# A change to a kernel

A Trainium2 kernel in raw Bass. Each change is traced through the code before it is run; then its result is given, and at the end why.

## The kernel

This version passes the check below. Parts that the changes do not touch are left out, as marked.

~~~python
from contextlib import ExitStack
import concourse.bacc as _bacc
import concourse.mybir as _mybir
import numpy as np
from concourse.bass_utils import run_bass_kernel_spmd as _run
def build(nc, A, out):
    import concourse.bass as bass
    from concourse import mybir
    ALU = mybir.AluOpType
    ACT = mybir.ActivationFunctionType
    AX = mybir.AxisListType
    F32 = mybir.dt.float32
    U32 = mybir.dt.uint32
    F16 = mybir.dt.float16
    P = 128
    E = 128
    B = A["x"].shape[1]
    T = 128
    GB = 4
# ... lines 20 to 22 left out
    DH = E // H
# ... lines 24 to 31 left out
    with ExitStack() as ctx:
        def sb(name, shape, dt=F32):
            return ctx.enter_context(nc.sbuf_tensor(name, shape, dt))
        def sem(name):
            return ctx.enter_context(nc.semaphore(name))
        ps = ctx.enter_context(nc.psum_tensor("bank", [P, 8, 512], F32))
        banks = [ps[:, i, :] for i in range(8)]
        X = sb("X", [P, B, E])
# ... lines 40 to 47 left out
        ident = sb("ident", [P, P])
# ... lines 49 to 51 left out
        C = A["ctxT"].shape[2]
        NH = 16
        DX = E // NH
        QD = 4
        NQ = NH // QD
        KV = DX + 1
        cwq = sb("cwq", [P, E])
# ... lines 59 to 65 stand in the diff
        thr, mult = sb("thr", [P, 1]), sb("mult", [P, 1])
# ... lines 67 to 86 stand in the diff
        aT = sb("aT", [P, E])
        r2 = [sb(f"r2{p}", [P, E]) for p in range(2)]
        st2 = sb("st2", [P, 6])
# ... lines 90 to 96 stand in the diff
        NI = I // P
        N_TOK = B * T
        CAP = N_TOK + P
        LAST = NE * CAP
        NT = N_TOK * TOP // P + NE
# ... lines 102 to 105 left out
        QUAD = 4
# ... lines 107 to 111 left out
        WROW = I + NI * E + NI + E
        xs = nc.dram_tensor("xs", [LAST + P, ROW], F32).ap()
        ys = nc.dram_tensor("ys", [N_TOK * TOP, E], F32).ap()
        rw = sb("rw", [P, NE])
        rb = sb("rb", [P, NE])
        xrow = [sb(f"xrow{p}", [P, TOP, E + 4]) for p in range(4)]
        x2Tb = sb("x2Tb", [P, T])
# ... lines 119 to 131 stand in the diff
        gsum, grec = sb("gsum", [P, B]), sb("grec", [P, B])
        iotaE, baseE = sb("iotaE", [P, NE]), sb("baseE", [P, NE])
        upper16 = sb("upper16", [P, P], F16)
# ... lines 135 to 151 left out
        AT = [passing(f"AT{p}", [P, H, GB, T]) for p in range(2)]
# ... lines 153 to 164 left out
        FB = 2
        NF = B // FB
        YB = UNROLL
# ... lines 168 to 178 left out
        wall = expert_part("wall", [P, NE, WROW])
# ... lines 180 to 187 left out
        def s(name):
            if name not in S:
                S[name] = sem(name)
            return S[name]
        def pause(eng):
            eng.sem_inc(s("waits_over"), 1)
        block = ctx.enter_context(nc.Block())
        first_dma = {"wq": wq, "g1T": g1T, "g2": g2, "wv": wv}
        late_dma = {"wo": wo, "norm_w": norm_w}
        cross_dma = {"cwq": cwq, "cwqT": cwqT, "cwkvT": cwkvT, "cwcT": cwcT, "rw": rw, "rb": rb}
# ... lines 198 to 210 stand in the diff
        def weigh_rows(eng, f):
            y4 = yin[f % YB][:, :, :].rearrange("p c (k e) -> p c k e", k=TOP)
            share = gates[:, FB * f:FB * f + FB, :].unsqueeze(3).to_broadcast([P, FB, TOP, E])
            eng.wait_ge(s(f"rows_in{f % YB}"), 16 * (NT // UNROLL + 1 + f // YB) + 16)
            return eng.tensor_tensor(y4, y4, share, ALU.mult)
        def free(eng, name, n):
            if not (isinstance(n, int) and n < 1):
                eng.wait_ge(s(name), n)
# ... lines 219 to 228 left out
        def _(sp):
# ... lines 230 to 234 left out
            sp.dma_start(xTg[1][:, :], A["xT"][:, GC:2 * GC]).then_inc(s("xT_in1"), 16)
            for name, t in late_dma.items():
                sp.dma_start(t[:, :], A[name]).then_inc(s("late_in"), 16)
            sp.dma_start(X[:, :, :], A["x"]).then_inc(s("x_in"), 16)
            for name, t in cross_dma.items():
                sp.dma_start(t[:, :], A[name]).then_inc(s("cross_w_in"), 16)
# ... lines 241 to 274 stand in the diff
            sp.wait_ge(s("pads0"), 16 * (NE // 2 + 1))
            sp.wait_ge(s("pads1"), 16 * (NE // 2))
            for p in range(4):
                sp.wait_ge(s(f"scattered{p}"), 16 * TOP * (B // 4))
# ... lines 279 to 314 left out
        def _(pool):
            n = 0
            def done(ins):
                nonlocal n
                n += 1
                ins.then_inc(s("pool_setup"), 1)
                pool.wait_ge(s("pool_setup"), n)
            def keep(v, pattern, base, channel, fill=0.0, op=ALU.is_ge):
                done(pool.affine_select(out=v, in_=v, compare_op=op, fill=fill, base=base, pattern=pattern, channel_multiplier=channel))
# ... lines 324 to 346 left out
            def level_decay(g):
                free(pool, "decay_exp", 2 * g)
                for l, h in enumerate(HALVES):
# ... lines 350 to 352 left out
                    ins = pool.tensor_tensor(dlev[:, l, :].rearrange("p (n m) -> p n m", m=m), mids, anchor, ALU.subtract)
# ... lines 354 to 380 left out
            first_part_step(0)
            pool.wait_ge(s("decays"), 2 * 2)
# ... lines 383 to 394 stand in the diff
                keep(rows, [[DX, QD]], DX - 1, -1)
            done(pool.iota(iotaC[:, :], pattern=[[1, C]], base=0, channel_multiplier=0, allow_small_or_imprecise_dtypes=True))
            first_part_step(1)
            pool.wait_ge(s("decays"), 2 * 3)
            done(pool.memset(upper16[:, :], 1.0))
# ... lines 400 to 402 left out
            done(pool.iota(steps128[:, :], pattern=[[P, JT]], base=0, channel_multiplier=0, allow_small_or_imprecise_dtypes=True))
            done(pool.iota(tile_no[:, :], pattern=[[1, NL_]], base=0, channel_multiplier=0, allow_small_or_imprecise_dtypes=True))
            done(pool.memset(ones_e[:, :], 1.0))
            done(pool.memset(pad[:, 0:E], 0.0))
            done(pool.iota(pad[:, E:RW].bitcast(U32), pattern=[[1, 1]], base=NOWHERE, channel_multiplier=0))
# ... lines 408 to 439 stand in the diff
                pause(pool)
                for r in range(TOP):
                    pool.indirect_dma_start(words, bass.IndirectOffsetOnAxis(ap=slots[p][:, r:r + 1], axis=0),
                                            xrow[p][:, r, 0:RW], None).then_inc(s(f"scattered{p}"), 16)
# ... lines 444 to 451 stand in the diff
            scatter(0, B - 1)
            with pool.Fori(0, NT // UNROLL) as i:
# ... lines 454 to 462 left out
        def _(pe):
            psU, psQ, psG, psV = banks[0], banks[1], banks[2], banks[0]
            psN, psL = banks[3:5], {2: banks[5], 3: banks[6]}
            psO, psM, psY, psW = banks[7], banks[7], banks[7], banks[7]
            HP = [slice(h * DH, (h + 1) * DH) for h in range(H)]
# ... lines 468 to 475 left out
            def values1(g):
                pe.wait_ge(s("exps"), 2 * g + 1)
                for b in range(GB):
                    mm = pe.matmul(psV[:, b * E:(b + 1) * E], xTg[g % 2][:, b * T:(b + 1) * T], wv[:, :], start=True, stop=True)
                mm.then_inc(s("v_ps"), 1)
            def near_levels(g):
# ... lines 482 to 487 left out
                for n in range(2):
                    rows = slice(64 * n, 64 * n + 32)
                    for b in range(GB):
                        for h in range(H):
                            mm = pe.matmul(psN[h][rows, 256 + b * 32:256 + (b + 1) * 32], Lk[1][HP[h], b * T + 64 * n:b * T + 64 * n + 32],
# ... lines 493 to 511 left out
            def attended(g):
# ... lines 513 to 516 left out
                for b in range(GB):
                    for h in range(H):
                        mm = pe.matmul(psO[HP[h], b * T:(b + 1) * T], v[g % 2][:, b * E + h * DH:b * E + (h + 1) * DH], AT[g % 2][:, h, b, :], start=True, stop=True)
# ... lines 520 to 523 left out
            def project_out(g):
                pe.wait_ge(s("on_ready"), g + 1)
                for b in range(GB):
                    mm = pe.matmul(psY[:, b * E:(b + 1) * E], on[:, b * T:(b + 1) * T], won[:, :], start=True, stop=True)
# ... lines 528 to 537 left out
            for g in range(NG + 1):
# ... lines 539 to 551 left out
                    values1(g + 1)
                if g < NG:
# ... lines 554 to 597 stand in the diff
                pe.wait_ge(s("E_ready"), NQ * b + NQ)
                free(pe, "outT_ready", b)
                for j in range(2 * half, 2 * half + 2):
                    mm = pe.matmul(psV[32 * j:32 * j + 32, :], w9[p][:, :], Ex[p % 2][:, j, :], start=True, stop=True)
                if half:
                    mm.then_inc(s("V_ps"), 1)
# ... lines 604 to 611 stand in the diff
                pe.wait_ge(s("onehot_ready"), b + 1)
                pe.matmul(psD[:, c_n:c_n + C], ones16[:, :], onehot[p % 2][:, :], start=True, stop=True)
# ... lines 614 to 625 stand in the diff
                b, p = 4 * i + c, c % 4
                pe.wait_ge(s("at_ready"), b + 1)
                free(pe, "aT_ready", b)
                pe.transpose(psT[:, 0:E], at[p % 2][:, :], ident[:, :]).then_inc(s("aT_ps"), 1)
            def route_turn(i, c):
# ... lines 631 to 635 left out
                pe.transpose(psT[:, E:E + T], xrow[p][:, 0, 0:E], ident[:, :]).then_inc(s("x2T_ps"), 1)
            def step(i, c):
# ... lines 638 to 646 stand in the diff
                    values(i, c - 2, 1)
                if there(i, c):
                    greatest(i, c, 0)
                if there(i, c - 3):
                    turn(i, c - 3)
                if there(i, c - 1):
# ... lines 653 to 665 stand in the diff
                    logits(i, c - 1, 2)
                if there(i, c + 1):
# ... lines 668 to 683 left out
                if there(i, c - 4):
                    pe.wait_ge(s("x2T_ready"), t - 3)
                    last = pe.matmul(psD[:, c_lg:c_lg + NE], x2Tb[:, :], rw[:, :], start=True, stop=True)
                if last:
# ... lines 688 to 693 stand in the diff
            pe.matmul(psC[:, 0:NE], ones16[:, :], before[:, :], start=True, stop=True).then_inc(s("count_ps"), 1)
            psX, psH, psY3 = banks[0:2], banks[2:5], banks[5:8]
            pe.wait_ge(s("E_ready"), NQ * B)
# ... lines 697 to 702 left out
            def hidden(i, p):
# ... lines 704 to 707 left out
                for c in range(NI):
                    mm = pe.matmul(psH[p % 3][:, c * P:(c + 1) * P], wcur[p % QUAD][:, c * P:(c + 1) * P], xinT[p % 4][:, :], start=True, stop=True)
                mm.then_inc(s("hid_ps"), 1)
            def outputs(i, p):
                pe.wait_ge(s("hid_ready"), NI * (i + 1))
                pe.wait_ge(s("y_ready"), i + 1)
                for c in range(NI):
                    mm = pe.matmul(psY3[p % 3][:, 0:E], hid[p % 3][:, c, :], wcur[p % QUAD][:, I + c * E:I + (c + 1) * E], start=(c == 0), stop=(c == NI - 1))
# ... lines 716 to 725 left out
            def expert_sum(f):
# ... lines 727 to 731 left out
                for j in range(TOP):
                    mm = pe.matmul(banks[f % 4][:, 0:FB * E].rearrange("p (c e) -> p c e", c=FB), ident[:, :], yin[f % YB][:, :, j * E:(j + 1) * E],
# ... lines 734 to 741 left out
        def _(act):
# ... lines 743 to 796 left out
            def normal(g):
                act.wait_ge(s("norm_steps"), 4 * g + 4)
                for b in range(GB):
                    ins = act.activation(X[:, g * GB + b, :], r1[:, b * E:(b + 1) * E], ACT.Identity, scale=rs1[:, b:b + 1], bias=nm1[:, b:b + 1])
# ... lines 801 to 812 left out
            for g in range(NG + 1):
# ... lines 814 to 830 left out
                if g + 1 < NG:
# ... lines 832 to 838 stand in the diff
                free(act, "rs2_ready", b)
# ... lines 840 to 842 left out
            def front(i, c):
                b, p = 4 * i + c, c % 4
# ... lines 845 to 861 stand in the diff
                free(act, "V_ps", b - 1)
                act.activation(Ex[p % 2][:, j, :], psL2[j % 2][0:C, :], ACT.Exp).then_inc(s("E_ready"), 1)
# ... lines 864 to 868 left out
            def turned(i, c):
# ... lines 870 to 872 left out
                act.activation(aT[:, :], psT[:, 0:E], ACT.Copy).then_inc(s("aT_ready"), 1)
            def route(i, c):
# ... lines 875 to 877 left out
                act.activation(x2Tb[:, :], psT[:, E:E + T], ACT.Copy).then_inc(s("x2T_ready"), 1)
# ... lines 879 to 886 stand in the diff
                    values(i, c - 2)
                if there(i, c - 3):
# ... lines 889 to 898 stand in the diff
                    route(i, c - 4)
                if there(i, c - 1):
                    weights(i, c - 1, 3)
            steps(act, step)
# ... lines 903 to 948 left out
        def _(dve):
            psQ, psL, psO, psY = banks[1], {2: banks[5], 3: banks[6]}, banks[7], banks[7]
            HP = [slice(h * DH, (h + 1) * DH) for h in range(H)]
# ... lines 952 to 998 left out
            def level_take(g, l):
# ... lines 1000 to 1006 left out
                src = psL[l][:, :].rearrange("p (m n r) -> p m n r", n=nb, r=h)
# ... lines 1008 to 1010 left out
            def leaf_take(g):
# ... lines 1012 to 1014 left out
                src = ps[:, 3:5, :].rearrange("p d (b t) -> p (d b) t", t=T)
# ... lines 1016 to 1029 left out
            def moments(g):
                dve.wait_ge(s("norm_steps"), 4 * g + 1)
                for b in range(GB):
                    ins = dve.bn_stats(st1[:, b, :], r1[:, b * E:(b + 1) * E])
                ins.then_inc(s("norm_steps"), 1)
            def combined(g):
                dve.wait_ge(s("norm_steps"), 4 * g + 2)
                pause(dve)
                for b in range(GB):
                    ins = dve.bn_aggr(mv1[:, b, :], st1[:, b, :])
                ins.then_inc(s("norm_steps"), 1)
            def shift(g):
                dve.wait_ge(s("log_steps"), 4 * g + 4)
# ... lines 1043 to 1052 stand in the diff
            scan(0)
            query(0)
            dve.wait_ge(s("late_in"), 16 * len(late_dma))
            dve.tensor_scalar(won[:, :], wo[:, :], norm_w[:, 0:1], None, ALU.mult).then_inc(s("won_ready"), 1)
            dve.wait_ge(s("dve_setup"), dve_setup["zeros"])
            dve.wait_ge(s("pool_setup"), setup_steps["masks"])
            for g in range(NG + 1):
# ... lines 1060 to 1090 left out
                    shift(g - 1)
                if g + 1 < NG:
# ... lines 1093 to 1099 stand in the diff
            def normal(i, c):
                b, p, q = 4 * i + c, c % 4, i + c // 4
                dve.wait_ge(s("rs2_ready"), b + 1)
                if not (isinstance(q, int) and q < 1):
                    dve.wait_ge(s(f"x2_saved{p}"), 16 * q)
                    dve.wait_ge(s(f"scattered{p}"), 16 * TOP * q)
                dve.tensor_scalar(xrow[p][:, :, 0:E], r2[p % 2][:, :].unsqueeze(1).to_broadcast([P, TOP, E]), mv2[p % 2][:, 0:1], rs2[p % 2][:, 0:1],
                                  ALU.subtract, ALU.mult).then_inc(s("x2_ready"), 1)
                dve.tensor_copy(xrow[p][:, :, E:RW].bitcast(U32), results[:, bass.ds(b, 1), :].rearrange("p b k -> p k b")).then_inc(s("row_to"), 1)
# ... lines 1109 to 1155 stand in the diff
                    free(dve, "x2_ready", tail_n - 1)
                    xb = X[:, :, :].rearrange("p b e -> p (b e)")[:, bass.ds(tail_n * E, E)]
                    dve.tensor_tensor(r2[tail_p % 2][:, :], psD[:, c_y2:c_y2 + E], xb, ALU.add).then_inc(s("tail_steps"), 1)
                if value:
                    dve.wait_ge(s("rden_ready"), value_n + 1)
                    free(dve, "aT_ps", value_n - 1)
                    dve.tensor_tensor(at[value_p % 2][:, :].rearrange("p (j h d) -> p h j d", h=QD, d=DX), av[:, :, :, 0:DX],
                                      rden[:, :].rearrange("p (h j) -> p h j", h=QD).unsqueeze(3).to_broadcast([P, QD, NQ, DX]),
                                      ALU.mult).then_inc(s("at_ready"), 1)
                if following:
                    maxima(i, c + 1, 0)
                if place:
                    dve.wait_ge(s("before_ready"), place_n + 1)
# ... lines 1169 to 1177 stand in the diff
                if route:
                    dve.wait_ge(s("lgs_ready"), route_n + 1)
# ... lines 1180 to 1190 stand in the diff
                    dve.bn_aggr(mv2[tail_p % 2][:, :], st2[:, :]).then_inc(s("mv2_ready"), 1)
# ... lines 1192 to 1223 stand in the diff
                nonlocal chain
                chain += 1
                ins.then_inc(s("table_steps"), 1)
# ... lines 1227 to 1247 left out
            dve.wait_ge(s("top_saved"), B)
            dve.tensor_tensor(gates[:, :, :], topl[:, :, :], topl[:, :, 0:1].to_broadcast([P, B, TOP]), ALU.subtract).then_inc(s("gates0"), 1)
            dve.wait_ge(s("gates1"), 1)
            then(dve.tensor_reduce(gsum[:, :], gates[:, :, :], AX.X, ALU.add))
            then(dve.reciprocal(grec[:, :], gsum[:, :]))
# ... lines 1253 to 1259 stand in the diff
            def results_out(i, written, p):
                dve.wait_ge(s("result_ps"), i + 1)
# ... lines 1262 to 1287 left out
            def stats(f):
                dve.wait_ge(s("r3_ready"), f + 1)
                for c in range(FB):
                    ins = dve.bn_stats(st3[f % 2][:, c, :], r3[f % 4][:, c, :])
                ins.then_inc(s("st3_ready"), 1)
            def spread(f):
                dve.wait_ge(s("st3_ready"), f + 1)
                pause(dve)
                for c in range(FB):
                    ins = dve.bn_aggr(mv3[f % 4][:, c, :], st3[f % 2][:, c, :])
# ... lines 1298 to 1316 left out
    B, T, E = x.shape
# ... lines 1318 to 1332 left out
    B, T, E = np.asarray(inputs["x"]).shape
    nc = _bacc.Bacc("TRN2", target_bir_lowering=False, num_devices=1)
    A = {name: nc.dram_tensor(name + "_dram", a.shape, _mybir.dt.from_np(a.dtype), kind="ExternalInput").ap() for name, a in laid.items()}
# ... lines 1336 to 1340 left out
~~~

## The check

Each version is built for the chip and then run in the instruction-level simulator with its race detector on. The run must end, and the outputs must be finite and agree with the reference within bounds. A version can fail by a data race, a semaphore race, a deadlock, NaN or inf, wrong values, a read of memory that it has not written, or a refusal by the build. The simulator fills memory that was never written with NaN and refuses most reads of bytes that still belong to an earlier tile. The race detector takes semaphore waits and drains, with what follows from them, as order. Queue order serves between TensorE's matmuls and transposes, except in the row-tile case below; on another engine it does not order a compute instruction's write after an earlier compute instruction's read, whatever the distance. It also counts as data races, when nothing orders them, two engines on one PSUM bank and 32-partition quadrant, reads included; two matmuls from different row tiles of one tiling mode into one bank and quadrant; and two Pool instructions in which different Q7 cores both read or both write the same 16 partitions, the cores being counted from each operand's start partition. A wait on an engine's compute instruction covers its earlier compute instructions. Most reads of SBUF or PSUM bytes last written under another tensor's name are refused, padding included.

## Change 1, to the kernel above

~~~diff
--- before.py
+++ after.py
@@ -59,7 +59,6 @@
         cwqT = sb("cwqT", [P, E])
         cwkvT = sb("cwkvT", [P, 2 * DX])
         cwcT = sb("cwcT", [P, E])
-        wqs = sb("wqs", [P, NQ, 3, QD * DX])
         wks = sb("wks", [P, P // DX, DX])
         ident16, ones16 = sb("ident16", [P, P], F16), sb("ones16", [P, P], F16)
         iotaC = sb("iotaC", [P, C])
@@ -67,20 +66,21 @@
         bmask = sb("bmask", [P, QD], F16)
         x1s = [sb(f"x1s{p}", [P, E]) for p in range(4)]
         ctxs = [sb(f"ctxs{p}", [P, C]) for p in range(4)]
-        FW = E + 2 * C
+        FW = E + C
+        c_k, c_v = FW, FW + C
         Fs = [sb(f"Fs{p}", [P, FW]) for p in range(4)]
         mv9 = [sb(f"mv9{p}", [C, KV]) for p in range(4)]
         qs = [sb(f"qs{p}", [P, NQ, T], F16) for p in range(4)]
         top8 = sb("top8", [P, 8])
         idx8 = sb("idx8", [P, 8], U32)
-        idxf = sb("idxf", [P, 1])
+        qhl = [sb(f"qhl{p}", [P, 2, T], F16) for p in range(2)]
+        qtrip = nc.dram_tensor("qtrip", [4, 2, P, T], F16).ap()
         onehot = [sb(f"onehot{p}", [P, C], F16) for p in range(2)]
-        src = [sb(f"src{p}", [P, C], F16) for p in range(2)]
+        src = [sb(f"src{p}", [P, C], F16) for p in range(4)]
         bd = [sb(f"bd{p}", [P, QD, C], F16) for p in range(4)]
         w9 = [sb(f"w9{p}", [C, 32]) for p in range(4)]
-        picks = sb("picks", [P, NQ, KV])
         outT = sb("outT", [P, QD * T])
-        mx16 = [sb(f"mx16{p}", [P, NH], F16) for p in range(2)]
+        mx16 = [sb(f"mx16{p}", [P, NQ, 1 + QD], F16) for p in range(2)]
         Ex = [sb(f"Ex{p}", [C, NQ, QD * T]) for p in range(2)]
         rden = sb("rden", [P, NH])
         at = [sb(f"at{p}", [P, E]) for p in range(2)]
@@ -90,7 +90,8 @@
         mv2 = [sb(f"mv2{p}", [P, 2]) for p in range(2)]
         ln2 = sb("ln2", [P, 1])
         rs2 = [sb(f"rs2{p}", [P, 1]) for p in range(2)]
-        c_av, c_y2, c_s, c_n, c_n1, c_lg, c_rk = 0, 144, 272, 352, 430, 432, 448
+        MASK, TOPS = 96, 96 + 1 + QD
+        c_y2, c_s, c_n, c_n1, c_lg, c_rk = 0, 128, 208, 288, 290, 306
         NE = A["rw"].shape[1]
         TOP = 4
         I = A["w1"].shape[2]
@@ -119,13 +120,11 @@
         lgs = sb("lgs", [P, NE])
         rtop = sb("rtop", [P, 8])
         ridx = sb("ridx", [P, 8], U32)
-        topi = sb("topi", [P, TOP])
         onehots = sb("onehots", [P, TOP, NE])
         slotsel = sb("slotsel", [P, TOP, NE])
         chosen = sb("chosen", [P, NE], F16)
         before = sb("before", [P, NE], F16)
         slot_e = sb("slot_e", [P, NE])
-        slotf = sb("slotf", [P, TOP])
         slots = [sb(f"slots{p}", [P, TOP], U32) for p in range(4)]
         results = sb("results", [P, B, TOP], U32)
         topl, gates = (sb(n, [P, B, TOP]) for n in ("topl", "gates"))
@@ -198,13 +197,13 @@
         MASKED = -30000.0
         SCALE = float(1.0 / np.sqrt(np.float32(DX)))
         FIRST, FULL, REST = -3, 9, B - 3
-        def steps(eng, step):
+        def steps(eng, step, rest=REST):
             for c in range(FIRST, FULL):
                 step(0, c)
-            with eng.Fori(0, (REST - FULL) // 4) as i:
+            with eng.Fori(0, (rest - FULL) // 4) as i:
                 for d in range(4):
                     step(i, FULL + d)
-            for c in range(REST, B + 5):
+            for c in range(rest, B + 5):
                 step(0, c)
         def there(i, c):
             return not isinstance(i, int) or 0 <= c < B
@@ -241,34 +240,54 @@
             for g in range(2, NG):
                 sp.wait_ge(s("v_ps"), g - 1)
                 sp.dma_start(xTg[g % 2][:, :], A["xT"][:, g * GC:(g + 1) * GC]).then_inc(s(f"xT_in{g % 2}"), 16)
+            Xf = X[:, :, :].rearrange("p b e -> p (b e)")
             def fetch(b, p):
-                sp.dma_start(x1s[p][:, :], X[:, :, :].rearrange("p b e -> p (b e)")[:, bass.ds(b * E, E)]).then_inc(s(f"cross_in{p}"), 16)
+                sp.dma_start(x1s[p][:, :], Xf[:, bass.ds(b * E, E)]).then_inc(s(f"cross_in{p}"), 16)
                 sp.dma_start(ctxs[p][:, :], A["ctxT"].rearrange("b p c -> p b c")[:, bass.ds(b, 1), :]).then_inc(s(f"cross_in{p}"), 16)
-            def refetch(b, p):
+            def refetch(i, c):
+                b, p = 4 * i + c, c % 4
                 sp.wait_ge(s("F_ps"), b + 1)
                 pause(sp)
                 fetch(b + 4, p)
-            def save(b, p):
+            def save(i, c):
+                b, p = 4 * i + c, c % 4
                 sp.wait_ge(s("x2_ready"), b + 1)
                 pause(sp)
-                sp.dma_start(X[:, :, :].rearrange("p b e -> p (b e)")[:, bass.ds(b * E, E)], xrow[p][:, 0, 0:E]).then_inc(s(f"x2_saved{p}"), 16)
+                sp.dma_start(Xf[:, bass.ds(b * E, E)], xrow[p][:, 0, 0:E]).then_inc(s(f"x2_saved{p}"), 16)
+            def query_trip(i, c):
+                b, p = 4 * i + c, c % 4
+                sp.wait_ge(s("qlo_ready"), b + 1)
+                pause(sp)
+                free(sp, "L2_ps", NQ * (b - 3))
+                pause(sp)
+                sp.dma_start(qtrip[p].rearrange("k p t -> p k t"), qhl[p % 2][:, :, :]).then_inc(s("q_out"), 16)
+                sp.wait_ge(s("q_out"), 16 * b + 16)
+                pause(sp)
+                for r, kind in enumerate((0, 0, 1)):
+                    sp.dma_start(qs[p][32 * r:32 * r + 32, :, :], qtrip[p, kind].rearrange("(j q) t -> q j t", j=NQ)).then_inc(s(f"q_in{p}"), 16)
+            w1v, w2v = A["w1"].rearrange("e p i -> p e i"), A["w2"].rearrange("e (c p) d -> c p e d", p=P)
+            wall_parts = [(slice(0, I), w1v)] + [(slice(I + n * E, I + (n + 1) * E), w2v[n]) for n in range(NI)]
+            def expert_weights(n):
+                cols, view = wall_parts[n // 4]
+                e = slice(n % 4 * NE // 4, (n % 4 + 1) * NE // 4)
+                sp.dma_start(wall[:, e, cols], view[:, e, :]).then_inc(s("wall_in"), 16)
+            WALL_DMAS = 4 * (1 + NI)
             sp.wait_ge(s("x1_ready"), 1)
             for b in range(GB):
                 fetch(b, b)
             sp.wait_ge(s("x1_ready"), NG)
-            sp.dma_start(wall[:, :, 0:I], A["w1"].rearrange("e p i -> p e i")).then_inc(s("wall_in"), 16)
-            for c in range(NI):
-                sp.dma_start(wall[:, :, I + c * E:I + (c + 1) * E], A["w2"].rearrange("e (c p) d -> c p e d", p=P)[c]).then_inc(s("wall_in"), 16)
             sp.dma_start(wall[:, :, 2 * I:2 * I + NI], A["b1T"]).then_inc(s("wall_in"), 16)
             sp.dma_start(wall[:, :, 2 * I + NI:WROW], A["b2rep"]).then_inc(s("wall_in"), 16)
-            for b in range(8):
-                refetch(b, b % 4)
-            with sp.Fori(0, B // 4 - 3) as i:
-                for p in range(4):
-                    refetch(4 * i + 8 + p, p)
-                    save(4 * i + p, p)
-            for b in range(B - 12, B):
-                save(b, b % 4)
+            def step(i, c):
+                if there(i, c + 1):
+                    query_trip(i, c + 1)
+                if there(i, c + 3) and there(i, c + 7):
+                    refetch(i, c + 3)
+                if there(i, c - 4):
+                    save(i, c - 4)
+                if isinstance(i, int) and 0 <= c - FIRST < WALL_DMAS:
+                    expert_weights(c - FIRST)
+            steps(sp, step, REST - 4)
             sp.wait_ge(s("table_steps"), PAD_STEPS)
             pad_rows(sp, 0)
             sp.dma_start(xs[LAST:LAST + P, 0:RW], pad[:, :]).then_inc(s("pads0"), 16)
@@ -383,12 +402,13 @@
             done(pool.memset(ones16[:, :], 1.0))
             done(pool.memset(ident16[:, :], 0.0))
             keep(ident16[:, :], [[-1, P]], 0, 1, fill=1.0, op=ALU.not_equal)
-            done(pool.memset(thr[:, :], 0.5))
-            done(pool.memset(thr[96:96 + QD, :], 1e9))
-            done(pool.memset(mult[:, :], MASKED / (P - 96 - QD)))
-            done(pool.memset(mult[96:96 + QD, :], -1.0))
+            done(pool.memset(thr[:, :], 1e9))
+            done(pool.memset(thr[MASK:MASK + 1, :], 0.5))
+            done(pool.memset(mult[:, :], -1.0))
+            done(pool.memset(mult[MASK:MASK + 1, :], MASKED))
             done(pool.memset(bmask[:, :], 1.0))
-            keep(bmask[96:96 + QD, :], [[-1, QD]], 0, 1, op=ALU.is_equal)
+            keep(bmask[MASK:P, :], [[-1, QD]], -1, 1, op=ALU.is_equal)
+            done(pool.memset(bmask[MASK:MASK + 1, :], 1.0))
             for blk in range(3):
                 rows = bmask[32 * blk:32 * blk + 32, :]
                 keep(rows, [[-DX, QD]], 0, 1)
@@ -408,32 +428,24 @@
             done(pool.iota(iotaE[:, :], pattern=[[1, NE]], base=0, channel_multiplier=0, allow_small_or_imprecise_dtypes=True))
             first_part_step(2)
             pool.wait_ge(s("decays"), 2 * 4)
+            for p in range(2):
+                done(pool.memset(mx16[p][:, :, 0:1], 1.0))
             for p in range(4):
-                done(pool.memset(qs[p][96:128, :, :], 1.0))
+                done(pool.memset(qs[p][MASK:MASK + 1, :, :], 1.0))
+                done(pool.memset(src[p][MASK:P, :], 0.0))
                 done(pool.memset(mv9[p][:, DX:KV], 1.0))
                 done(pool.memset(w9[p][:, :], 0.0))
-            done(pool.memset(picks[:, :, :], 0.0))
-            keep(picks[:, :, :], [[-32, NQ], [-1, KV]], 0, 1, fill=1.0, op=ALU.not_equal)
             setup_steps["cross"] = n
             for g in range(3, NG):
                 first_part_step(g)
             words = xs.rearrange("n w -> (n w)").unsqueeze(1)
-            def key_halves(i, c):
-                b, p = 4 * i + c, c % 4
-                mk = Fs[p][:, E + C:E + 2 * C]
-                pool.wait_ge(s("F_ready"), b + 1)
-                free(pool, "bd_ready", b - 1)
-                pause(pool)
-                pool.tensor_copy(src[p % 2][0:96, :], mk[0:96, :]).then_inc(s("src_steps"), 1)
-                pool.wait_ge(s("src_steps"), 2 * b + 1)
-                pool.tensor_tensor(src[p % 2][0:32, :], mk[0:32, :], src[p % 2][0:32, :], ALU.subtract).then_inc(s("src_steps"), 1)
             def keys(i, c):
                 b, p = 4 * i + c, c % 4
-                pool.wait_ge(s("src_steps"), 2 * b + 2)
+                pool.wait_ge(s("klo_ready"), b + 1)
                 pool.wait_ge(s("aux_ready"), b + 1)
                 free(pool, "L2_ps", NQ * (b - 3))
-                pool.tensor_tensor(bd[p][:, :, :], src[p % 2][:, :].unsqueeze(1).to_broadcast([P, QD, C]),
-                                   bmask[:, :].unsqueeze(2).to_broadcast([P, QD, C]), ALU.mult).then_inc(s("bd_ready"), 1)
+                pool.tensor_tensor(bd[p][0:TOPS, :, :], src[p][0:TOPS, :].unsqueeze(1).to_broadcast([TOPS, QD, C]),
+                                   bmask[0:TOPS, :].unsqueeze(2).to_broadcast([TOPS, QD, C]), ALU.mult).then_inc(s("bd_ready"), 1)
             def scatter(i, c):
                 b, p = 4 * i + c, c % 4
                 pool.wait_ge(s("slots_ready"), b + 1)
@@ -444,8 +456,6 @@
             def step(i, c):
                 if there(i, c + 1):
                     keys(i, c + 1)
-                if there(i, c + 2):
-                    key_halves(i, c + 2)
                 if there(i, c - 6):
                     scatter(i, c - 6)
             steps(pool, step)
@@ -554,44 +564,43 @@
                     near_levels(g)
                 if g >= 1:
                     project_out(g - 1)
-            psF, psQx, psD, psL1, psV, psL2, psT = banks[0], banks[1], banks[2], banks[3], banks[4], banks[5:7], banks[7]
+            psF, psQx, psB, psD, psL1, psV, psL2, psT = banks[0], banks[0][:, 384:512], banks[1], banks[2], banks[3], banks[4], banks[5:7], banks[7]
             pe.wait_ge(s("pool_setup"), setup_steps["cross"])
-            pe.wait_ge(s("wqs_ready"), 2)
+            pe.wait_ge(s("wks_ready"), 1)
             pe.wait_ge(s("x1_ready"), NG)
             def front(i, c):
                 b, p = 4 * i + c, c % 4
                 pe.wait_ge(s(f"cross_in{p}"), 32 * (i + c // 4) + 32)
-                free(pe, "F_ready", b)
+                free(pe, "klo_ready", b)
+                free(pe, "qlo_ready", b - 1)
                 pe.transpose(psF[:, 0:E], x1s[p][:, :], ident[:, :])
                 pe.matmul(psF[:, E:E + C], cwq[:, :], ctxs[p][:, :], start=True, stop=True)
-                pe.matmul(psF[:, E + C:E + 2 * C], wks[:, :, :].rearrange("p r d -> p (r d)"), ctxs[p][:, :], start=True, stop=True)
-                pe.matmul(psF[0:C, FW:FW + DX], ctxs[p][:, :], cwkvT[:, DX:2 * DX], start=True, stop=True).then_inc(s("F_ps"), 1)
+                pe.matmul(psF[:, c_k:c_k + C], wks[:, :, :].rearrange("p r d -> p (r d)"), ctxs[p][:, :], start=True, stop=True)
+                pe.matmul(psF[0:C, c_v:c_v + DX], ctxs[p][:, :], cwkvT[:, DX:2 * DX], start=True, stop=True).then_inc(s("F_ps"), 1)
             def queries(i, c):
                 b, p = 4 * i + c, c % 4
-                pe.wait_ge(s("F_ready"), b + 1)
-                free(pe, "qlo_ready", b)
-                for j in range(NQ):
-                    mm = pe.matmul(psQx[0:96, j * T:(j + 1) * T], wqs[:, j, :, :].rearrange("p r d -> p (r d)"), Fs[p][:, 0:E], start=True, stop=True)
-                mm.then_inc(s("Qx_ps"), 1)
+                if there(i, c + 1):
+                    pe.wait_ge(s("klo_ready"), b + 2)
+                pe.matmul(psQx, cwqT[:, :], Fs[p][:, 0:E], start=True, stop=True).then_inc(s("Qx_ps"), 1)
             def greatest(i, c, j):
                 b, p = 4 * i + c, c % 4
                 pe.wait_ge(s("bd_ready"), b + 1)
-                pe.wait_ge(s("qlo_ready"), b + 1)
+                pe.wait_ge(s(f"q_in{p}"), 48 * (i + c // 4) + 48)
                 free(pe, "mx_ready", NQ * b + j)
-                pe.matmul(psL1[:, 0:QD * C], qs[p][:, j, :], bd[p][:, :, :].rearrange("p h c -> p (h c)"), start=True, stop=True).then_inc(s("L1_ps"), 1)
+                pe.matmul(psL1[:, 0:QD * C], qs[p][0:MASK + 1, j, :], bd[p][0:MASK + 1, :, :].rearrange("p h c -> p (h c)"), start=True, stop=True).then_inc(s("L1_ps"), 1)
             def maxrows(i, c):
                 b, p = 4 * i + c, c % 4
                 pe.wait_ge(s("mx_ready"), NQ * b + NQ)
                 free(pe, "E_ready", NQ * b - 1)
                 for j in range(NQ):
-                    mm = pe.matmul(psL2[0][96:96 + QD, j * T:(j + 1) * T], mx16[p % 2][:, QD * j:QD * j + QD], ident16[:, :], start=True, stop=True)
+                    mm = pe.matmul(psL2[0][MASK:TOPS, j * T:(j + 1) * T], mx16[p % 2][:, j, :], ident16[:, :], start=True, stop=True)
                 mm.then_inc(s("M_ps"), 1)
             def logits(i, c, j):
                 b, p = 4 * i + c, c % 4
                 pe.wait_ge(s("qmax_ready"), b + 1)
                 free(pe, "E_ready", NQ * b + j - 1)
                 for h in range(QD):
-                    mm = pe.matmul(psL2[j % 2][0:C, h * T:(h + 1) * T], bd[p][:, h, :], qs[p][:, j, :], start=True, stop=True)
+                    mm = pe.matmul(psL2[j % 2][0:C, h * T:(h + 1) * T], bd[p][0:TOPS, h, :], qs[p][0:TOPS, j, :], start=True, stop=True)
                 mm.then_inc(s("L2_ps"), 1)
             def values(i, c, half):
                 b, p = 4 * i + c, c % 4
@@ -604,8 +613,9 @@
             def back(i, c):
                 b = 4 * i + c
                 pe.wait_ge(s("outT_ready"), b + 1)
+                free(pe, "at_ready", b)
                 for h in range(QD):
-                    mm = pe.matmul(psD[:, c_av + h * NQ * KV:c_av + (h + 1) * NQ * KV], outT[:, h * T:(h + 1) * T], picks[:, :, :].rearrange("p j v -> p (j v)"), start=True, stop=True)
+                    mm = pe.transpose(psB[:, h * P:(h + 1) * P], outT[:, h * T:(h + 1) * T], ident[:, :])
                 return mm
             def selection(i, c):
                 b, p = 4 * i + c, c % 4
@@ -614,12 +624,10 @@
                 return pe.matmul(psD[0:C, c_n1:c_n1 + 1], onehot[p % 2][:, :], ones16[:, 0:1], start=True, stop=True)
             def bank_left(i, c):
                 t = 4 * i + c
-                if there(i, c - 2):
-                    pe.wait_ge(s("at_ready"), t - 1)
-                elif there(i, c - 3):
+                if there(i, c - 3):
                     pe.wait_ge(s("tail_steps"), 2 * (t - 3) + 1)
                 elif there(i, c + 2):
-                    pe.wait_ge(s("select_steps"), 3 * (t + 2) + 2)
+                    pe.wait_ge(s("select_steps"), 2 * (t + 2) + 2)
                 elif there(i, c - 5):
                     pe.wait_ge(s("slot_e_ready"), t - 4)
             def turn(i, c):
@@ -638,9 +646,6 @@
                 t = 4 * i + c
                 if there(i, c - 1):
                     maxrows(i, c - 1)
-                if there(i, c + 3):
-                    front(i, c + 3)
-                if there(i, c - 1):
                     logits(i, c - 1, 0)
                 if there(i, c - 2):
                     values(i, c - 2, 0)
@@ -653,13 +658,14 @@
                     logits(i, c - 1, 1)
                 if there(i, c):
                     greatest(i, c, 1)
+                if there(i, c + 3):
+                    front(i, c + 3)
                 last = None
                 bank_left(i, c - 1)
                 if there(i, c + 2):
                     pe.wait_ge(s("F_ready"), t + 3)
                     p = (c + 2) % 4
                     last = pe.matmul(psD[:, c_s:c_s + C], Fs[p][:, 0:E], Fs[p][:, E:E + C], start=True, stop=True)
-                    queries(i, c + 2)
                 if there(i, c):
                     greatest(i, c, 2)
                 if there(i, c - 1):
@@ -688,6 +694,8 @@
                     last.then_inc(s("bank_ps"), 1)
                 else:
                     pe.sem_inc(s("bank_ps"), 1)
+                if there(i, c + 2):
+                    queries(i, c + 2)
             steps(pe, step)
             psC = banks[0]
             pe.wait_ge(s("before_ready"), B + 1)
@@ -832,7 +840,7 @@
                     level_exp(g + 1)
                 if g >= 1:
                     normal(g - 1)
-            psF, psQx, psV, psL2, psT = banks[0], banks[1], banks[4], banks[5:7], banks[7]
+            psF, psQx, psV, psL2, psT = banks[0], banks[0][:, 384:512], banks[4], banks[5:7], banks[7]
             def scales(i, c):
                 b, p = 4 * i + c, c % 4
                 act.wait_ge(s("mv2_ready"), b + 1)
@@ -845,17 +853,20 @@
                 act.wait_ge(s("F_ps"), b + 1)
                 free(act, "bd_ready", b - 3)
                 free(act, "bank_ps", b - 4)
-                act.activation(mv9[p][:, 0:DX], psF[0:C, FW:FW + DX], ACT.Copy)
+                act.activation(mv9[p][:, 0:DX], psF[0:C, c_v:c_v + DX], ACT.Copy)
+                act.activation(src[p][0:MASK, :], psF[0:MASK, c_k:c_k + C], ACT.Copy)
                 act.activation(Fs[p][:, :], psF[:, 0:FW], ACT.Copy).then_inc(s("F_ready"), 1)
             def queries(i, c):
                 b, p = 4 * i + c, c % 4
                 act.wait_ge(s("Qx_ps"), b + 1)
+                if not (isinstance(i, int) and b < 2):
+                    act.wait_ge(s(f"q_in{(c - 2) % 4}"), 48 * (i + (c - 2) // 4) + 48)
+                act.activation(qhl[p % 2][:, 0, :], psQx, ACT.Copy).then_inc(s("qhi_ready"), 1)
+            def maxrows(i, c):
+                b, p = 4 * i + c, c % 4
+                act.wait_ge(s("M_ps"), b + 1)
                 free(act, "L2_ps", NQ * (b - 3))
-                act.activation(qs[p][0:96, :, :].rearrange("p j t -> p (j t)"), psQx[0:96, :], ACT.Copy).then_inc(s("qhi_ready"), 1)
-            def maxrows(i, c):
-                b, p = 4 * i + c, c % 4
-                act.wait_ge(s("M_ps"), b + 1)
-                act.activation(qs[p][96:96 + QD, :, :].rearrange("p j t -> p (j t)"), psL2[0][96:96 + QD, :], ACT.Copy).then_inc(s("qmax_ready"), 1)
+                act.activation(qs[p][MASK:TOPS, :, :].rearrange("p j t -> p (j t)"), psL2[0][MASK:TOPS, :], ACT.Copy).then_inc(s("qmax_ready"), 1)
             def weights(i, c, j):
                 b, p = 4 * i + c, c % 4
                 act.wait_ge(s("L2_ps"), NQ * b + j + 1)
@@ -879,8 +890,8 @@
             def step(i, c):
                 if there(i, c - 1):
                     maxrows(i, c - 1)
-                if there(i, c + 3):
-                    front(i, c + 3)
+                if there(i, c + 1):
+                    queries(i, c + 1)
                 if there(i, c - 1):
                     weights(i, c - 1, 0)
                 if there(i, c - 2):
@@ -889,10 +900,10 @@
                     turned(i, c - 3)
                 if there(i, c - 1):
                     weights(i, c - 1, 1)
+                if there(i, c + 3):
+                    front(i, c + 3)
                 if there(i, c - 4):
                     scales(i, c - 4)
-                if there(i, c + 2):
-                    queries(i, c + 2)
                 if there(i, c - 1):
                     weights(i, c - 1, 2)
                 if there(i, c - 4):
@@ -1043,10 +1054,7 @@
                 dve.scalar_tensor_tensor(nm1[:, :], mv1[:, :, 0], -1.0, rs1[:, :], ALU.mult, ALU.mult).then_inc(s("norm_steps"), 1)
             def cross_weights():
                 dve.wait_ge(s("cross_w_in"), 16 * len(cross_dma))
-                for r in range(3):
-                    ins = dve.tensor_copy(wqs[:, :, r, :], cwqT[:, :].rearrange("p (j d) -> p j d", j=NQ))
-                ins.then_inc(s("wqs_ready"), 1)
-                dve.tensor_scalar(wks[:, :, :], cwkvT[:, 0:DX].unsqueeze(1).to_broadcast([P, P // DX, DX]), SCALE, None, ALU.mult).then_inc(s("wqs_ready"), 1)
+                dve.tensor_scalar(wks[:, :, :], cwkvT[:, 0:DX].unsqueeze(1).to_broadcast([P, P // DX, DX]), SCALE, None, ALU.mult).then_inc(s("wks_ready"), 1)
             cap_forget(0)
             cap_query(0)
             dve.wait_ge(s("dve_setup"), 2)
@@ -1093,7 +1101,7 @@
                     query(g + 1)
                 if g == 0:
                     cross_weights()
-            psQx, psD, psL1 = banks[1], banks[2], banks[3]
+            psF, psQx, psB, psD, psL1 = banks[0], banks[0][:, 384:512], banks[1], banks[2], banks[3]
             dve.wait_ge(s("pool_setup"), setup_steps["cross"])
             dve.tensor_scalar(baseE[:, :], capE[:, :], float(ROW), None, ALU.mult).then_inc(s("baseE_ready"), 1)
             dve.wait_ge(s("baseE_ready"), 1)
@@ -1109,47 +1117,52 @@
             def queries(i, c):
                 b, p = 4 * i + c, c % 4
                 dve.wait_ge(s("qhi_ready"), b + 1)
-                dve.memset(qs[p][96:96 + QD, :, :], 0.0)
-                lo = qs[p][64:96, :, :].rearrange("p j t -> p (j t)")
-                dve.tensor_tensor(lo, psQx[64:96, :], lo, ALU.subtract).then_inc(s("qlo_ready"), 1)
+                dve.tensor_tensor(qhl[p % 2][:, 1, :], psQx, qhl[p % 2][:, 0, :], ALU.subtract).then_inc(s("qlo_ready"), 1)
+            def key_rest(i, c):
+                b, p = 4 * i + c, c % 4
+                dve.wait_ge(s("F_ready"), b + 1)
+                dve.tensor_tensor(src[p][0:32, :], psF[0:32, c_k:c_k + C], src[p][0:32, :], ALU.subtract).then_inc(s("klo_ready"), 1)
             def maxima(i, c, j):
                 b, p = 4 * i + c, c % 4
                 dve.wait_ge(s("L1_ps"), NQ * b + j + 1)
                 if j == 0:
                     free(dve, "M_ps", b - 1)
-                dve.tensor_reduce(mx16[p % 2][:, QD * j:QD * j + QD], psL1[:, 0:QD * C].rearrange("p (h c) -> p h c", c=C), AX.X, ALU.max).then_inc(s("mx_ready"), 1)
+                dve.tensor_reduce(mx16[p % 2][:, j, 1:1 + QD], psL1[:, 0:QD * C].rearrange("p (h c) -> p h c", c=C), AX.X, ALU.max).then_inc(s("mx_ready"), 1)
             def step(i, c):
                 t = 4 * i + c
                 following = there(i, c + 1)
+                if c == FIRST:
+                    key_rest(0, 0)
                 dve.wait_ge(s("bank_ps"), t - FIRST + 1)
                 pause(dve)
+                if there(i, c + 2):
+                    queries(i, c + 2)
                 select, select_n, select_p = there(i, c + 2), t + 2, (c + 2) % 4
                 count, count_n, count_p = there(i, c + 1), t + 1, (c + 1) % 4
                 value, value_n, value_p = there(i, c - 2), t - 2, (c - 2) % 4
                 tail, tail_n, tail_p = there(i, c - 3), t - 3, (c - 3) % 4
                 route, route_n = there(i, c - 4), t - 4
                 place, place_n, place_p = there(i, c - 5), t - 5, (c - 5) % 4
-                av = psD[:, c_av:c_av + NH * KV].rearrange("p (h j v) -> p h j v", h=QD, v=KV)
+                av = psB[:, :].rearrange("p (h j v) -> p h j v", h=QD, j=NQ)
                 scores = psD[:, c_s:c_s + C]
                 if count:
-                    free(dve, "bd_ready", count_n - 1)
-                    dve.tensor_scalar(src[count_p % 2][96:128, :], psD[96:128, c_n:c_n + C], thr[96:128, 0:1], mult[96:128, 0:1], ALU.is_le, ALU.mult)
+                    dve.tensor_scalar(src[count_p][MASK:TOPS, :], psD[MASK:TOPS, c_n:c_n + C], thr[MASK:TOPS, 0:1], mult[MASK:TOPS, 0:1], ALU.is_le, ALU.mult)
                     dve.tensor_scalar(w9[count_p][:, 0:KV], mv9[count_p][:, :], psD[0:C, c_n1:c_n1 + 1], None, ALU.mult).then_inc(s("aux_ready"), 1)
                 if select:
-                    free(dve, "select_steps", 3 * select_n)
+                    free(dve, "select_steps", 2 * select_n)
                     pause(dve)
                     dve.max(top8[:, :], scores).then_inc(s("select_steps"), 1)
                 if value:
                     free(dve, "at_ready", value_n)
                     dve.reciprocal(rden[:, :].rearrange("p (h j) -> p h j", h=QD), av[:, :, :, DX]).then_inc(s("rden_ready"), 1)
                 if route:
-                    free(dve, "route_steps", 4 * route_n)
+                    free(dve, "route_steps", 3 * route_n)
                     dve.tensor_tensor(lgs[:, :], psD[:, c_lg:c_lg + NE], rb[:, :], ALU.add).then_inc(s("lgs_ready"), 1)
                 if place:
-                    free(dve, "place_steps", 2 * place_n)
+                    free(dve, "place_steps", place_n)
                     dve.scalar_tensor_tensor(slot_e[:, :], psD[:, c_rk:c_rk + NE], float(ROW), baseE[:, :], ALU.mult, ALU.add).then_inc(s("slot_e_ready"), 1)
                 if select:
-                    dve.wait_ge(s("select_steps"), 3 * select_n + 1)
+                    dve.wait_ge(s("select_steps"), 2 * select_n + 1)
                     pause(dve)
                     dve.max_index(idx8[:, :], top8[:, :], scores).then_inc(s("select_steps"), 1)
                 if tail:
@@ -1169,9 +1182,6 @@
                     dve.tensor_tensor(before[:, :], before[:, :], chosen[:, :], ALU.add).then_inc(s("before_ready"), 1)
                     dve.wait_ge(s("slot_e_ready"), place_n + 1)
                     dve.tensor_tensor(slotsel[:, :, :], onehots[:, :, :], slot_e[:, :].unsqueeze(1).to_broadcast([P, TOP, NE]), ALU.mult).then_inc(s("place_steps"), 1)
-                if select:
-                    dve.wait_ge(s("select_steps"), 3 * select_n + 2)
-                    dve.tensor_copy(idxf[:, :], idx8[:, 0:1]).then_inc(s("select_steps"), 1)
                 if tail:
                     dve.wait_ge(s("tail_steps"), 2 * tail_n + 1)
                     dve.bn_stats(st2[:, :], r2[tail_p % 2][:, :]).then_inc(s("tail_steps"), 1)
@@ -1180,11 +1190,13 @@
                     pause(dve)
                     dve.max(rtop[:, :], lgs[:, :]).then_inc(s("route_steps"), 1)
                 if place:
-                    dve.wait_ge(s("place_steps"), 2 * place_n + 1)
-                    dve.tensor_reduce(slotf[:, :], slotsel[:, :, :], AX.X, ALU.add).then_inc(s("place_steps"), 1)
+                    dve.wait_ge(s("place_steps"), place_n + 1)
+                    dve.wait_ge(s("row_to"), place_n + 1)
+                    with nc.allow_low_precision(reason="whole numbers below 2 to the 24"):
+                        dve.tensor_reduce(slots[place_p][:, :], slotsel[:, :, :], AX.X, ALU.add).then_inc(s("slots_ready"), 1)
                 if select:
-                    dve.wait_ge(s("select_steps"), 3 * select_n + 3)
-                    dve.tensor_scalar(onehot[select_p % 2][:, :], iotaC[:, :], idxf[:, 0:1], None, ALU.is_equal).then_inc(s("onehot_ready"), 1)
+                    dve.wait_ge(s("select_steps"), 2 * select_n + 2)
+                    dve.tensor_scalar(onehot[select_p % 2][:, :], iotaC[:, :], idx8[:, 0:1], None, ALU.is_equal).then_inc(s("onehot_ready"), 1)
                 if tail:
                     dve.wait_ge(s("tail_steps"), 2 * tail_n + 2)
                     pause(dve)
@@ -1192,32 +1204,26 @@
                 if following:
                     maxima(i, c + 1, 1)
                 if route:
-                    dve.wait_ge(s("route_steps"), 4 * route_n + 1)
+                    dve.wait_ge(s("route_steps"), 3 * route_n + 1)
                     pause(dve)
                     dve.max_index(ridx[:, :], rtop[:, :], lgs[:, :]).then_inc(s("route_steps"), 1)
                     dve.tensor_copy(topl[:, bass.ds(route_n, 1), :], rtop[:, 0:TOP].unsqueeze(1)).then_inc(s("top_saved"), 1)
-                if place:
-                    dve.wait_ge(s("place_steps"), 2 * place_n + 2)
-                    dve.wait_ge(s("row_to"), place_n + 1)
-                    dve.tensor_copy(slots[place_p][:, :], slotf[:, :]).then_inc(s("slots_ready"), 1)
                 if route:
-                    dve.wait_ge(s("route_steps"), 4 * route_n + 2)
-                    dve.tensor_copy(topi[:, :], ridx[:, 0:TOP]).then_inc(s("route_steps"), 1)
-                    dve.wait_ge(s("route_steps"), 4 * route_n + 3)
-                    dve.tensor_tensor(onehots[:, :, :], iotaE[:, :].unsqueeze(1).to_broadcast([P, TOP, NE]), topi[:, :].unsqueeze(2).to_broadcast([P, TOP, NE]),
+                    dve.wait_ge(s("route_steps"), 3 * route_n + 2)
+                    dve.tensor_tensor(onehots[:, :, :], iotaE[:, :].unsqueeze(1).to_broadcast([P, TOP, NE]), ridx[:, 0:TOP].unsqueeze(2).to_broadcast([P, TOP, NE]),
                                       ALU.is_equal).then_inc(s("route_steps"), 1)
-                    dve.wait_ge(s("route_steps"), 4 * route_n + 4)
+                    dve.wait_ge(s("route_steps"), 3 * route_n + 3)
                     with nc.allow_low_precision(reason="a sum of one at most"):
                         dve.tensor_reduce(chosen[:, :], onehots[:, :, :].rearrange("p k e -> p e k"), AX.X, ALU.add).then_inc(s("chosen_ready"), 1)
+                if there(i, c + 4):
+                    key_rest(i, c + 4)
                 if following:
                     maxima(i, c + 1, 2)
                 if there(i, c - 3):
                     normal(i, c - 3)
                 if following:
                     maxima(i, c + 1, 3)
-                if there(i, c + 3):
-                    queries(i, c + 3)
-            steps(dve, step)
+            steps(dve, step, REST - 4)
             psC = banks[0]
             chain = 0
             def then(ins):
@@ -1253,7 +1259,7 @@
             then(dve.tensor_tensor(gates[:, :, :], gates[:, :, :], grec[:, :].unsqueeze(2).to_broadcast([P, B, TOP]), ALU.mult))
             psY3 = banks[5:8]
             wrow = wall[:, :, :].rearrange("p e w -> p (e w)")
-            dve.wait_ge(s("wall_in"), 16 * (NI + 3))
+            dve.wait_ge(s("wall_in"), 16 * (4 * (1 + NI) + 2))
             dve.sem_inc(s("y_ready"), 3)
             def expert_weights(i, p, col):
                 dve.tensor_copy(wcur[p % QUAD][:, :], wrow[:, bass.ds(dve.snap(col, min_val=0, max_val=(NE - 1) * WROW), WROW)]).then_inc(s("w_ready"), 1)
~~~

### Trace

1. Hunks in order.
 - Buffers: `wqs`, `picks`, `idxf`, `topi`, `slotf` go. `Fs` narrows, `src` grows to 4, `qhl` and DRAM `qtrip` are new, `mx16` gains a ones column.
 - psD columns are repacked; `steps` takes `rest`.
 - SP: one stepped loop with `query_trip`, `refetch`, `save` and split `wall` loads.
 - Pool: mask rows 96..100 change, `key_halves` is removed, `bd` is cut to 101 rows.
 - PE: psQx moves into bank 0, psB is bank 1, `back` becomes transposes, `front` and `queries` move.
 - ACT: `front` also writes `src`; `queries` writes `qhl`.
 - DVE: `key_rest` is new, `queries` moves, and the select, route and place chains shorten.

2. Columns. The old `c_n` to `c_n1` gap was 78, so C is at most 78. Bank 0 then holds x 0:128, the product of `cwq` and `ctxs` to 206, keys 206:284, values 284:292, and psQx at 384:512. The psD regions are 0:128, 128:206, 208:286, 288, 290 and 306; no overlap. SBUF shrinks: 1536 bytes for `wqs` and 1248 for `Fs` outweigh 1024 for `qhl` and 312 for `src`.

3. Arithmetic. psQx row 32j+q is query column 32j+q, and `"(j q) t -> q j t"` puts it in row q, slot j. Kinds (0,0,1) give rows hi, hi, lo. `src` rows 0:32 hold the key remainder and rows 32:96 the high part, giving hi·lo + hi·hi + lo·hi. Row 96 is 1 times MASKED where the count is at most 0.5. Rows 97+q carry the maximum times -1, with `bmask` keeping channel-1==q. `maxrows` rewrites row 96 with 1.0 from the ones column. For `back`, the transpose puts head h, group j, value v at column 128h+32j+v, which matches `av`.

4. Unwritten bytes? `outT` rows come from 32-column `w9`, zeroed by Pool. `bd` reads `src[0:101]`: ACT writes 0:96, DVE 96:101. `greatest` reads `qs` rows 0:97, from DMA and the memset; `logits` waits `qmax_ready` for 97:101. Every byte has a writer.

5. Bank 0 is shared by three engines. Can two meet? At step c (item t), PE `front(t+3)` waits `klo_ready` t+3 and `qlo_ready` t+2. So `key_rest(t+2)` and DVE `queries(t+1)` are finished, and the latter followed ACT through `qhi_ready`. ACT reads psF after `F_ps`; DVE `key_rest` waits `F_ready`, signalled by ACT's last copy. PE `queries(t+2)` waits `klo_ready` t+4, so both readers of front t+3 are done. ACT then reads psQx after `Qx_ps`, and DVE after `qhi_ready`. The chain is serial, as the Trainium skill's PSUM page demands per bank and quadrant.

6. The tail: `queries(B-1)` at step B-3 has no `front(B)` before it. Is psQx of item B-2 still being read? DVE reads it at the start of step B-4. PE's `greatest(B-3, 1)` waits `maxima(B-3, 0)`, later in that DVE step. Its wait covers the read.

7. Deadlock through DVE `queries`, now early? DVE step c needs ACT `queries(t+2)` in ACT step c+1, behind ACT `maxrows(t)`. That needs PE `maxrows(t)` opening step c+1, hence `mx_ready` 4t+4 from DVE step c-1. PE ends step c with `klo_ready` t+4, from `key_rest(t+3)` in DVE step c-1. That waits ACT `front(t+3)` in ACT step c, which needs PE `front` after `greatest(t,1)`; `maxima(t,0)` precedes `key_rest`. `qlo_ready` t+2 comes at the start of DVE step c-1. `turn(t-3)` needs `at_ready` t-2, also in DVE step c-1 before `key_rest`. No cycle.

8. First trips. Step -3: front(0), ACT copies, DVE runs `key_rest(0,0)` before its bank wait. Step -2: front(1) needs `klo_ready` 1; `key_rest(1)` follows in DVE step -3; queries(0) needs 2. Step -1: front(2) needs `qlo_ready` 1, from DVE step -2 after ACT step -1's first action. It starts.

9. Loop bounds. With `REST - 4` the dynamic c reaches B-8, so `key_rest(c+4)` reaches B-4 and refetch's b+4 reaches B-1. Trips are (B-16)/4. Expert loads need 4*(1+NI) static steps; twelve exist before the loop, enough for NI=2. The definition of I is an input not printed; a larger NI would leave `wall_in` short. The printed lines do not decide NI.

10. Query trip. `q_out` has one DMA in flight, waited at 16b+16. `q_in{p}` gets 48 per round, and the next round waits `L2_ps` through item b-4, whose matmuls followed `greatest`'s wait. That also frees `qtrip[p]` and `qs[p]`. Is `qhl[p%2]` overwritten early? ACT waits `q_in` of item b-2, issued after `q_out`, so the read is complete. The Trainium skill's DMA page makes the full count the proof that data landed; all waits use full counts.

11. `Fs` reuse: `queries` now follows the `bank_ps` increment, so `free(act, "bank_ps", b - 4)` no longer covers it. ACT `front(b)` also waits `F_ps`, from PE step b-3, after `queries(b-4)` in step b-6. The read is covered.

12. `src` reuse: ACT waits `bd_ready` b-3, so Pool has read item b-4. DVE's count write lost its own wait, but DVE earlier waited `F_ready` of the same item in `key_rest`, which carries it. `klo_ready` and `aux_ready` together cover all rows Pool reads.

13. Shortened DVE chains, write after read. `idx8`: `max_index(n)` against `onehot(n-1)`. PE `selection(n-1)` waits `onehot_ready`, and its step's `bank_ps` is waited by DVE before `max_index(n)`; ordered. `slotsel(n)` against the reduce of n-1: `place_steps` no longer counts the reduce. In that earlier step the route `max_index` is issued after the reduce, and DVE waits `route_steps` 3r+2, which covers it; route item n exists whenever place n follows. `ridx` is guarded by `route_steps` 3n, whose third increment is the reader `onehots`.

14. psB and psD. `back` waits `at_ready` b, so item b-1's reads are done. In `bank_left` the last psD read is the tail add, waited by `tail_steps`; before tails exist it is `max_index`, count 2(t+2)+2. The later psX use of bank 1 follows `before_ready` B+1, after the last `at_ready`.

15. Legality. A U32 [P,1] scalar beside F32 data is allowed: the Trainium skill's scalar-operand page says it converts on load. The U32 reduce output sits under `allow_low_precision`. Matmul outputs start at 96 with five rows; K of 97 or 101 from partition 0 is ordinary. Pool touches no PSUM.

16. No fault follows from the printed lines. The riskiest new access is PE's psQx write into bank 0 beside psF, closed by `pe.wait_ge(s("klo_ready"), b + 2)` with front's `qlo_ready` wait. What remains open is NI and the builder's view of the U32 scalar. The forecast is a pass.

Verdict before the run: it passes the check (chance of passing: 80 in 100).

### Result

The version passed the check.

## Why change 1 passed

A near version read memory that it had not written, or went out of bounds:

~~~text
RuntimeError: Attempt to read data for sbuf tensor qs0 (id: 51) accessed memory that's partially uninitialized
~~~

From that version to this one:

~~~diff
--- before.py
+++ after.py
@@ -258,4 +258,5 @@
                 b, p = 4 * i + c, c % 4
                 sp.wait_ge(s("qlo_ready"), b + 1)
+                pause(sp)
                 free(sp, "L2_ps", NQ * (b - 3))
                 pause(sp)
@@ -431,4 +432,5 @@
                 done(pool.memset(mx16[p][:, :, 0:1], 1.0))
             for p in range(4):
+                done(pool.memset(qs[p][MASK:MASK + 1, :, :], 1.0))
                 done(pool.memset(src[p][MASK:P, :], 0.0))
                 done(pool.memset(mv9[p][:, DX:KV], 1.0))
@@ -1130,10 +1132,10 @@
                 t = 4 * i + c
                 following = there(i, c + 1)
-                if there(i, c + 1):
-                    queries(i, c + 1)
+                if c == FIRST:
+                    key_rest(0, 0)
                 dve.wait_ge(s("bank_ps"), t - FIRST + 1)
                 pause(dve)
-                if there(i, c + 3):
-                    key_rest(i, c + 3)
+                if there(i, c + 2):
+                    queries(i, c + 2)
                 select, select_n, select_p = there(i, c + 2), t + 2, (c + 2) % 4
                 count, count_n, count_p = there(i, c + 1), t + 1, (c + 1) % 4
@@ -1214,4 +1216,6 @@
                     with nc.allow_low_precision(reason="a sum of one at most"):
                         dve.tensor_reduce(chosen[:, :], onehots[:, :, :].rearrange("p k e -> p e k"), AX.X, ALU.add).then_inc(s("chosen_ready"), 1)
+                if there(i, c + 4):
+                    key_rest(i, c + 4)
                 if following:
                     maxima(i, c + 1, 2)
@@ -1220,5 +1224,5 @@
                 if following:
                     maxima(i, c + 1, 3)
-            steps(dve, step)
+            steps(dve, step, REST - 4)
             psC = banks[0]
             chain = 0
~~~

The easiest place to break was row `MASK` (96) of `qs`. `greatest` reads `qs[p][0:MASK + 1, j, :]`, so 97 rows. The three `q_in` DMAs fill rows 0:96 only. ACT `maxrows` does write row 96, but for the same item it runs after all four `greatest` matmuls, since it needs `M_ps`, which needs `mx_ready`.

For the first item in each of the four buffers, the only earlier writer is `done(pool.memset(qs[p][MASK:MASK + 1, :, :], 1.0))`. PE waits for it through `pe.wait_ge(s("pool_setup"), setup_steps["cross"])`. Later items find 1.0 there again, because column 0 of `mx16` is 1.0 and `maxrows` transposes it into row 96.

The near version lacks that memset. Its message names `qs0` as partially uninitialized, which fits rows 0:96 written and row 96 not. The reader is likely `greatest` on item 0, as the message names only the tensor. The version before the change was covered by `pool.memset(qs[p][96:128, :, :], 1.0)`.

The rule, that such a read of never-written memory is refused, comes from the check and the message. The other differing hunks do not write `qs`; their separate effect is not run.

On a chip. No chip run of this version is shown, and a pass in the simulator leaves that open.

The trace in hindsight. Step 4 decided it: "`greatest` reads `qs` rows 0:97, from DMA and the memset" names the writer whose absence failed the near version. It left out the `pool_setup` wait that orders that memset.

One premise is wrong, in step 11: `free(act, "bank_ps", b - 4)` never covered the read of item b-4. `bank_ps` is t+4 after step t, so the wait reaches only step b-8, and `queries(b-4)` runs in step b-6. The step's conclusion through `F_ps` holds. The recount agrees: with C at most 78, the `psF` columns of bank 0 end by 292, `queries(t+2)` waits `klo_ready` t+4, the last c of the `REST - 4` loops (SP and DVE) is B-8, and 12 static steps equal 4*(1+2).

Step 9 left NI open because the definition of its input is not printed; the pass shows `wall_in` was reached. Step 13 leans on the call of `selection`, partly in left-out lines. The pass also settles step 16's doubt about the U32 scalar for this build and simulator.

To carry over. When a wide setup memset is narrowed and a matmul's operand rows are recut, check every row of the first read in each rotating buffer for an earlier writer; a later per-item rewrite does not serve the first read.
